# A change to a kernel

A Trainium2 kernel in raw Bass. Each change is traced through the code before it is run; then its result is given, and at the end why.

## The inputs

From the reference program:

~~~python
kernel_name = 'mk_sandwich_d1_jaxref_r8_128839'
_drawn_inputs = setup_inputs
def setup_inputs(seed: int=0):
    np.random.seed(seed)
    _w = jnp.asarray
    def _L0_attn_setup():
        import jax, jax.numpy as jnp
        import numpy as np
        INFTY_APPROX = 1e+30
        ROTARY_BASE = 10000.0
        ATTN_SCALE = 1.0 / 128.0
        def rope(x):
            T, D = (x.shape[-2], x.shape[-1])
            half = D // 2
            pos = jnp.arange(T, dtype=jnp.float32)[:, None]
            freqs = jnp.power(ROTARY_BASE, -jnp.arange(half, dtype=jnp.float32) / half)[None, :]
            rad = pos * freqs
            cos = jnp.cos(rad).astype(x.dtype)
            sin = jnp.sin(rad).astype(x.dtype)
            even, odd = jnp.split(x, 2, axis=-1)
            r_even = even * cos - odd * sin
            r_odd = even * sin + odd * cos
            return jnp.concatenate([r_even, r_odd], axis=-1)
        key = jax.random.key(seed)
        ks = jax.random.split(key, 5)
        B, T, M, H, D = (2, 256, 256, 16, 128)
        stddev = M ** (-0.5)
        return {'x': jax.random.normal(ks[0], (B, T, M), dtype=jnp.float32), 'wq': stddev * jax.random.normal(ks[1], (M, H, D), dtype=jnp.float32), 'wk': stddev * jax.random.normal(ks[2], (M, H, D), dtype=jnp.float32), 'wv': stddev * jax.random.normal(ks[3], (M, H, D), dtype=jnp.float32), 'wo': stddev * jax.random.normal(ks[4], (H, D, M), dtype=jnp.float32)}
    _L0_attn_in = _L0_attn_setup()
    def _L0_ffn_setup():
        import jax, jax.numpy as jnp
        import numpy as np
        ALPHA = 1.702
        LIMIT = 7.0
        TOP_K = 4
        B, S, H = (1, 128, 256)
        E, D = (16, 256)
        key = jax.random.key(seed)
        ks = jax.random.split(key, 7)
        s = 0.02
        return {'hidden_states': jax.random.normal(ks[0], (B, S, H), dtype=jnp.float32), 'router_weight': jax.random.normal(ks[1], (E, H), dtype=jnp.float32) * s, 'router_bias': jax.random.normal(ks[2], (E,), dtype=jnp.float32) * s, 'gate_up_proj': jax.random.normal(ks[3], (E, H, 2 * D), dtype=jnp.float32) * s, 'gate_up_proj_bias': jax.random.normal(ks[4], (E, 2 * D), dtype=jnp.float32) * s, 'down_proj': jax.random.normal(ks[5], (E, D, H), dtype=jnp.float32) * s, 'down_proj_bias': jax.random.normal(ks[6], (E, H), dtype=jnp.float32) * s}
    _L0_ffn_in = _L0_ffn_setup()
    _d = {'L0_attn_x': _L0_attn_in['x'], 'L0_attn_wq': _L0_attn_in['wq'], 'L0_attn_wk': _L0_attn_in['wk'], 'L0_attn_wv': _L0_attn_in['wv'], 'L0_attn_wo': _L0_attn_in['wo'], 'L0_ffn_router_weight': _L0_ffn_in['router_weight'], 'L0_ffn_router_bias': _L0_ffn_in['router_bias'], 'L0_ffn_gate_up_proj': _L0_ffn_in['gate_up_proj'], 'L0_ffn_gate_up_proj_bias': _L0_ffn_in['gate_up_proj_bias'], 'L0_ffn_down_proj': _L0_ffn_in['down_proj'], 'L0_ffn_down_proj_bias': _L0_ffn_in['down_proj_bias']}
    _x0 = _d['L0_attn_x']
    _d['L0_attn_x'] = jax.random.normal(jax.random.fold_in(jax.random.key(seed), 1), (4, 256, 256), dtype=_x0.dtype)
    del _x0
    return _d
def setup_inputs(seed=0):
    import zlib
    import numpy as np
    out = dict(_drawn_inputs(seed))
    spreads = {}
    factors = {}
    for name, (base, spread) in spreads.items():
        noise = np.random.default_rng([zlib.crc32(name.encode()), seed]).standard_normal(out[name].shape)
        drawn = base * np.exp(spread * noise) if base else spread * noise
        out[name] = jnp.asarray(drawn.astype(out[name].dtype))
    for name, factor in factors.items():
        out[name] = (out[name] * factor).astype(out[name].dtype)
    return out
~~~

## The kernel

This version passes the check below. Parts that the changes do not touch are left out, as marked.

~~~python
from contextlib import ExitStack
import numpy as np
import concourse.bass as bass
from concourse import mybir
F32 = mybir.dt.float32
F32R = mybir.dt.float32r
ALU = mybir.AluOpType
ACT = mybir.ActivationFunctionType
AX_X = mybir.AxisListType.X
P = 128
B, T, M = 4, 256, 256
H, D = 16, 128
E, DF, TOP = 16, 256, 4
N = B * T
KM = M // P
TILES = N // P
HALF = N // 2
GROUPS = H // 2
PAIRS = 2 * B
QK_CHUNKS = 8
LEAD = 4
EPS = 1e-5
NEG = -1e30
ALPHA, LIMIT = 1.702, 7.0
SENTINEL = -3.0e38
FILL = 3.0e38
def pair_head(p):
    return (p // 2) % 2
def pair_batch(p):
    return 2 * (p // 4) + p % 2
def block_kernel(nc, x_d, wq_d, wk_d, wv_d, wo_d, rw_d, rb_d, gu_d, gub_d, dn_d, dnb_d,
                 rope_cos_d, rope_sin_d, mask_d, ident_d, out_d):
    ctx = ExitStack()
    with ctx:
        def sb(name, shape, dt=F32):
            return ctx.enter_context(nc.sbuf_tensor(name, shape, dt))
        def sem(name):
            return ctx.enter_context(nc.semaphore(name))
        x = sb("x", [P, TILES, M])
        xn = sb("xn", [P, TILES, M])
        xT_h = sb("xT_h", [P, KM, N], F32R)
        xT_l = sb("xT_l", [P, KM, N], F32R)
        attn = sb("attn", [P, TILES, M])
        moe = sb("moe", [P, TILES, M])
# ... lines 45 to 54 left out
        minus_half = sb("minus_half", [P, 2])
        raw_qk = [sb(f"raw_qk{a}", [P, 2, KM, D]) for a in range(2)]
        qk_h = [sb(f"qk_h{a}", [P, 2, KM, D], F32R) for a in range(2)]
        qk_l = [sb(f"qk_l{a}", [P, 2, KM, D], F32R) for a in range(2)]
        raw_v = sb("raw_v", [P, KM, 2 * D])
        wv_h = sb("wv_h", [P, KM, 2 * D], F32R)
        wv_l = sb("wv_l", [P, KM, 2 * D], F32R)
        raw_o = [sb(f"raw_o{a}", [P, M]) for a in range(2)]
        wo_h = [sb(f"wo_h{a}", [P, M], F32R) for a in range(2)]
        wo_l = [sb(f"wo_l{a}", [P, M], F32R) for a in range(2)]
        qkT = sb("qkT", [P, 2, 4, HALF])
        V = sb("V", [P, B, 2, 2 * D])
# ... lines 67 to 75 left out
        oT_l = sb("oT_l", [P, 2, T], F32R)
        raw_gu = sb("raw_gu", [P, KM, 2 * DF])
        gu_h = [sb(f"gu_h{r}", [P, KM, 2, P], F32R) for r in range(2)]
        gu_l = [sb(f"gu_l{r}", [P, KM, 2, P], F32R) for r in range(2)]
        raw_dn = sb("raw_dn", [P, 2, M])
        dn_h = sb("dn_h", [P, 2, M], F32R)
        dn_l = sb("dn_l", [P, 2, M], F32R)
        gub_rows = sb("gub_rows", [2 * E, 2 * P])
        gate_bias = sb("gate_bias", [P, 2 * E])
        up_bias = sb("up_bias", [P, 2 * E])
        dnb = sb("dnb", [E, M])
        gate = sb("gate", [P, 2, HALF])
        glu = sb("glu", [P, 2, HALF])
        up = sb("up", [P, 2, HALF])
        act = sb("act", [P, 2, HALF])
        actT_h = sb("actT_h", [P, 2, N], F32R)
        actT_l = sb("actT_l", [P, 2, N], F32R)
        rw = sb("rw", [E, M])
        rwT_h = sb("rwT_h", [P, KM, E], F32R)
        rwT_l = sb("rwT_l", [P, KM, E], F32R)
        rb = sb("rb", [E, 1])
        logitsT = sb("logitsT", [E, N])
        logits = sb("logits", [P, TILES, E + 8])
        best = sb("best", [P, TILES, 8])
        marked = sb("marked", [P, TILES, E + 8])
        chosen = sb("chosen", [P, TILES, E])
        shifted = sb("shifted", [P, TILES, E])
        expo = sb("expo", [P, TILES, E])
        weight = sb("weight", [P, TILES, E])
        wsum = sb("wsum", [P, TILES])
        wrec = sb("wrec", [P, TILES])
        route = sb("route", [P, TILES, E])
        routeT = sb("routeT", [E, N])
        bank = [ctx.enter_context(nc.psum_tensor(f"bank{i}", [P, 512], F32)) for i in range(8)]
        ps_qk = bank[0:2]
        ps_s, ps_pT, ps_oT, ps_v = bank[2:6]
        ps_r = bank[6:8]
        ps_gu = [bank[0:2], bank[2:4]]
        ps_dn = [bank[4:6], bank[6:8]]
        XT_BANKS = [bank[i] for i in (2, 3, 4, 6, 0, 1, 4, 5)]
        dma_x = [sem(f"dma_x{u}") for u in range(4)]
        dma_ident = sem("dma_ident")
        dma_rope = sem("dma_rope")
        dma_mask = sem("dma_mask")
        dma_small = sem("dma_small")
        dma_qk = [sem(f"dma_qk{a}") for a in range(2)]
        dma_v = sem("dma_v")
        dma_o = [sem(f"dma_o{a}") for a in range(2)]
        dma_gu = sem("dma_gu")
        dma_dn = sem("dma_dn")
        dma_out = sem("dma_out")
        pool_const = sem("pool_const")
        pool_rstd = sem("pool_rstd")
        pool_shift = sem("pool_shift")
        pool_sin = sem("pool_sin")
        pool_qk = [sem(f"pool_qk{a}") for a in range(2)]
        pool_v = sem("pool_v")
        pool_o = [sem(f"pool_o{a}") for a in range(2)]
        pool_gu = [sem(f"pool_gu{r}") for r in range(2)]
        pool_dn = sem("pool_dn")
        pool_act = sem("pool_act")
        act_norm = sem("act_norm")
        act_x = sem("act_x")
        act_moe = sem("act_moe")
        act_xT = sem("act_xT")
        act_logits = sem("act_logits")
        act_swap = sem("act_swap")
        act_exp = sem("act_exp")
        act_pT = sem("act_pT")
        act_v = sem("act_v")
        act_oT = sem("act_oT")
        act_qk = [sem(f"act_qk{a}") for a in range(2)]
# ... lines 148 to 155 left out
        dve_var = sem("dve_var")
        dve_xT = sem("dve_xT")
        dve_cos = sem("dve_cos")
        dve_rope = sem("dve_rope")
# ... lines 160 to 163 left out
        dve_attn = sem("dve_attn")
        dve_small = sem("dve_small")
        dve_route = sem("dve_route")
        dve_routeT = sem("dve_routeT")
# ... lines 168 to 172 left out
        pe_xT = sem("pe_xT")
# ... lines 174 to 183 left out
        pe_dnb = sem("pe_dnb")
        pe_gu = sem("pe_gu")
        pe_dn = sem("pe_dn")
        def halves_first(e):
            return isinstance(e, int) and e in (0, E - 1)
        def step_rc(e, q):
            return (q % 2, q // 2) if halves_first(e) else (q // 2, q % 2)
        NORMS = ([("x", u) for u in range(4)] + [("a", 0), ("a", 1), ("b", 0), ("b", 1), ("a", 2), ("a", 3), ("b", 2), ("b", 3)]
                 + [("moe", u) for u in range(4)])
        APPLIED = [n for n in NORMS if n[0] != "a"]
        V_CHUNK = {2: (0, 2), 3: (0, 3), 6: (1, 0), 7: (1, 1)}
# ... lines 195 to 203 left out
        def _(sp):
            def load_x(u):
                sp.dma_start(x[:, 2 * u:2 * u + 2, :], x_rows[:, 2 * u:2 * u + 2, :]).then_inc(dma_x[u], 16)
            def load_qk(a, g):
                sp.dma_start(raw_qk[a][:, 0, :, :], wq_cols[2 * g + a]).then_inc(dma_qk[a], 16)
                sp.dma_start(raw_qk[a][:, 1, :, :], wk_cols[2 * g + a]).then_inc(dma_qk[a], 16)
            def load_v(g):
                sp.dma_start(raw_v[:, :, :], wv_cols[g]).then_inc(dma_v, 16)
            def load_o(a, g):
                sp.dma_start(raw_o[a][:, :], wo_d[2 * g + a]).then_inc(dma_o[a], 16)
# ... lines 214 to 243 left out
            with sp.Fori(1, E) as e:
                sp.wait_ge(pool_gu[0], e)
                sp.wait_ge(pool_gu[1], e)
                sp.dma_start(raw_gu[:, :, :], gu_rows[e]).then_inc(dma_gu, 16)
                sp.wait_ge(pool_dn, e)
                sp.dma_start(raw_dn[:, :, :], dn_rows[e]).then_inc(dma_dn, 16)
            for u in range(4):
                sp.wait_ge(dve_out, u + 1)
                sp.dma_start(out_rows[:, 2 * u:2 * u + 2, :], xn[:, 2 * u:2 * u + 2, :]).then_inc(dma_out, 16)
            sp.wait_ge(dma_out, 16 * 4)
        @block.gpsimd
        def _(pool):
# ... lines 256 to 259 left out
            def power(kind, u):
                n = NORMS.index((kind, u))
                cols = slice(2 * n, 2 * n + 2)
                pool.wait_ge(dve_var, n + 1)
                pool.tensor_tensor(rstd[:, cols], var_eps[:, cols], minus_half[:, :], ALU.pow).then_inc(pool_rstd, 1)
                pool.wait_ge(pool_rstd, n + 1)
                pool.tensor_tensor(shift[:, cols], minus_mean[:, cols], rstd[:, cols], ALU.mult).then_inc(pool_shift, 1)
            def low(out, raw, high, ready, n, done):
                pool.wait_ge(ready, n)
                pool.tensor_tensor(out, raw, high.bitcast(F32), ALU.subtract).then_inc(done, 1)
            def low_qk(a, g):
                low(qk_l[a][:, :, :, :], raw_qk[a][:, :, :, :], qk_h[a][:, :, :, :], act_qk[a], g + 1, pool_qk[a])
            def low_v(g):
                low(wv_l[:, :, :], raw_v[:, :, :], wv_h[:, :, :], act_wv, g + 1, pool_v)
            def low_o(a, g):
                low(wo_l[a][:, :], raw_o[a][:, :], wo_h[a][:, :], act_wo[a], g + 1, pool_o[a])
            def times_sine(n, w):
                pool.wait_ge(act_swap, n + 1)
                v = by_sin[:, w, :].rearrange("p (b t) -> p b t", b=2)
                pool.tensor_tensor(v, v, rope_sin[:, :].unsqueeze(1).broadcast_to([P, 2, T]), ALU.mult).then_inc(pool_sin, 1)
            def slot(g, p, last):
                if not (last and p >= QK_CHUNKS - LEAD):
                    times_sine(QK_CHUNKS * g + p + LEAD, p % 2)
                if p == 1:
                    low_o(1, g)
                if not last:
                    if p == 2:
                        low_qk(0, g + 1)
                    if p == 4:
                        low_qk(1, g + 1)
                    if p == 5:
                        low_v(g + 1)
                    if p == 7:
                        low_o(0, g + 1)
            power("x", 0)
            power("x", 1)
            low_qk(0, 0)
            power("x", 2)
            low_qk(1, 0)
            power("x", 3)
            pool.wait_ge(dma_rope, 32)
            for n in range(LEAD):
                times_sine(n, n % 2)
                if n == 1:
                    low_v(0)
            low_o(0, 0)
            with pool.Fori(0, GROUPS - 1) as g:
                for p in range(PAIRS):
                    slot(g, p, False)
            for p in range(PAIRS):
                slot(GROUPS - 1, p, True)
            def gu_view(r):
                return raw_gu[:, :, :].rearrange("p k (d s) -> p k s d", s=2)[:, :, :, r * P:(r + 1) * P]
            def low_gu(r, e):
                low(gu_l[r][:, :, :, :], gu_view(r), gu_h[r][:, :, :, :], act_gu[r], e + 1, pool_gu[r])
            def low_dn(e):
                low(dn_l[:, :, :], raw_dn[:, :, :], dn_h[:, :, :], act_dn, e + 1, pool_dn)
            low_gu(0, 0)
            for kind, u in NORMS[4:12]:
                power(kind, u)
                if (kind, u) == ("a", 0):
                    low_gu(1, 0)
                if (kind, u) == ("a", 1):
                    low_dn(0)
            def low_act(e, q):
                r, c = step_rc(e, q)
                pool.wait_ge(act_act, 4 * e + q + 1)
                pool.tensor_tensor(actT_l[:, r, c * HALF:(c + 1) * HALF], act[:, q % 2, :],
                                   actT_h[:, r, c * HALF:(c + 1) * HALF].bitcast(F32),
                                   ALU.subtract).then_inc(pool_act, 1)
            def expert(e):
                low_gu(1, e)
                low_gu(0, e + 1)
                low_act(e, 0)
                low_act(e, 1)
                low_dn(e)
                low_act(e, 2)
                low_act(e, 3)
# ... lines 338 to 352 left out
        def _(sc):
            def copy(out, in_):
                return sc.activation(out, in_, ACT.Copy)
            def high_qk(a, g, free=True):
                sc.wait_ge(dma_qk[a], 32 * g + 32)
                if free:
                    sc.wait_ge(pe_qk, QK_CHUNKS * g - 2 + 2 * a)
                copy(qk_h[a][:, :, :, :], raw_qk[a][:, :, :, :]).then_inc(act_qk[a], 1)
            def high_v(g, free=True):
                sc.wait_ge(dma_v, 16 * g + 16)
                if free:
                    sc.wait_ge(pe_v, 4 * g)
                copy(wv_h[:, :, :], raw_v[:, :, :]).then_inc(act_wv, 1)
            def high_o(a, g, free=True):
                sc.wait_ge(dma_o[a], 16 * g + 16)
                if free:
                    sc.wait_ge(pe_r, PAIRS * g - (0 if a else 2))
                copy(wo_h[a][:, :], raw_o[a][:, :]).then_inc(act_wo[a], 1)
            def swap(n, w):
                sc.wait_ge(dve_cos, n + 1)
                sc.wait_ge(dve_rope, n - 1) if not (isinstance(n, int) and n < 2) else None
                copy(by_sin[0:64, w, :], ps_qk[w][64:128, :])
                copy(by_sin[64:128, w, :], ps_qk[w][0:64, :]).then_inc(act_swap, 1)
            def softmax_exp(g, p):
                k = PAIRS * g + p
                sc.wait_ge(dve_max, k + 1)
                if not (isinstance(k, int) and k < 2):
                    sc.wait_ge(pe_pT, k - 1)
                for i, (lo, hi) in enumerate([(0, P), (P, P + T)]):
                    e = sc.activation(prob[:, p % 2, lo:hi], score[:, p % 2, lo:hi], ACT.Exp,
                                      bias=row_bias[:, p % 2, i:i + 1], scale=-1.0,
                                      accum_out=row_sum[:, p % 2, i:i + 1])
                e.then_inc(act_exp, 1)
            def values(m, b, free):
                sc.wait_ge(pe_v, m + 1)
                if free is not None:
                    sc.wait_ge(pe_oT, free)
                copy(V[:, b, :, :], ps_v[:, :].rearrange("p (s c) -> p s c", s=2)).then_inc(act_v, 1)
            def oT_high(g, p):
                k = PAIRS * g + p
                sc.wait_ge(pe_oT, k + 1)
                if not (isinstance(k, int) and k < 2):
                    sc.wait_ge(pe_r, k - 1)
                copy(oT_h[:, p % 2, :], ps_oT[:, 0:T]).then_inc(act_oT, 1)
            def probT_out(g, p):
                sc.wait_ge(pe_pT, PAIRS * g + p + 1)
                copy(probT[:, :], ps_pT[:, 0:P + T]).then_inc(act_pT, 1)
            def slot(g, p, first, last):
                if not (first and p == 0):
                    oT_high(g - (p == 0), (p - 1) % PAIRS)
                if not (last and p == PAIRS - 1):
                    softmax_exp(g + (p == PAIRS - 1), (p + 1) % PAIRS)
                probT_out(g, p)
                if not (last and p >= QK_CHUNKS - LEAD):
                    swap(QK_CHUNKS * g + p + LEAD, p % 2)
                if p in V_CHUNK and not (last and V_CHUNK[p][0]):
                    dg, b = V_CHUNK[p]
                    free = None if first and not dg else PAIRS * (g + dg - 1) + 4 * (b // 2) + 2 + b % 2 + 1
                    values(4 * (g + dg) + b, b, free)
                if p == 1:
                    high_o(1, g, not first)
                if not last:
                    if p == 2:
                        high_qk(0, g + 1)
                    if p == 4:
                        high_qk(1, g + 1)
                    if p == 5:
                        high_v(g + 1)
                    if p == 7:
                        high_o(0, g + 1)
            def normalise(kind, u, out, src, each_tile=None):
                n = NORMS.index((kind, u))
                sc.wait_ge(pool_shift, n + 1)
                for i in range(2):
                    m = sc.activation(out[:, 2 * u + i, :], src[:, 2 * u + i, :], ACT.Identity,
                                      bias=shift[:, 2 * n + i:2 * n + i + 1], scale=rstd[:, 2 * n + i:2 * n + i + 1])
                    if each_tile is not None:
                        m.then_inc(each_tile, 1)
                if each_tile is None:
                    m.then_inc(act_norm, 1)
            def shift_x(u):
                n = NORMS.index(("a", u))
                sc.wait_ge(pool_shift, n + 1)
                for i in range(2):
                    m = sc.activation(x[:, 2 * u + i, :], x[:, 2 * u + i, :], ACT.Identity, bias=shift[:, 2 * n + i:2 * n + i + 1])
                m.then_inc(act_x, 1)
            def xT_high(n, bank_of):
                sc.wait_ge(pe_xT, n + 1)
                c = (n % 4) * T
                copy(xT_h[:, :, c:c + T], bank_of[:, :].rearrange("p (k t) -> p k t", k=KM)).then_inc(act_xT, 1)
            normalise("x", 0, xn, x)
            high_qk(0, 0, False)
            normalise("x", 1, xn, x)
            xT_high(0, XT_BANKS[0])
            xT_high(1, XT_BANKS[1])
            high_qk(1, 0, False)
            normalise("x", 2, xn, x)
            swap(0, 0)
            normalise("x", 3, xn, x)
            swap(1, 1)
            high_v(0, False)
            xT_high(2, XT_BANKS[2])
            swap(2, 0)
            xT_high(3, XT_BANKS[3])
            swap(3, 1)
            high_o(0, 0, False)
            values(0, 0, None)
            softmax_exp(0, 0)
            values(1, 1, None)
            for p in range(PAIRS):
                slot(0, p, True, False)
            with sc.Fori(1, GROUPS - 1) as g:
                for p in range(PAIRS):
                    slot(g, p, False, False)
            def gu_view(r):
                return raw_gu[:, :, :].rearrange("p k (d s) -> p k s d", s=2)[:, :, :, r * P:(r + 1) * P]
            def high_gu(r, e, free=True):
                sc.wait_ge(dma_gu, 16 * e + 16)
                if free:
                    sc.wait_ge(pe_gu, 3 if isinstance(e, int) and e == 1 and r == 0 else 4 * e - 2 + 2 * r)
                for k in range(KM):
                    c = copy(gu_h[r][:, k, :, :], gu_view(r)[:, k, :, :])
                c.then_inc(act_gu[r], 1)
            def high_dn(e, free=True):
                sc.wait_ge(dma_dn, 16 * e + 16)
                if free:
                    sc.wait_ge(pe_dn, 4 * e)
                copy(dn_h[:, :, :], raw_dn[:, :, :]).then_inc(act_dn, 1)
            for p in range(4):
                slot(GROUPS - 1, p, False, True)
            for p in range(4, PAIRS):
                oT_high(GROUPS - 1, p - 1)
                if p == 4:
                    softmax_exp(GROUPS - 1, p + 1)
                probT_out(GROUPS - 1, p)
                if p + 2 < PAIRS:
                    softmax_exp(GROUPS - 1, p + 2)
                if p in (4, 6):
                    high_gu((p - 4) // 2, 0, False)
                if p == 7:
                    high_dn(0, False)
            oT_high(GROUPS - 1, PAIRS - 1)
            def gelu(e, q, first):
                s = 4 * e + q
                sc.wait_ge(dve_gate, s + 1)
                if not (first and q < 2):
                    sc.wait_ge(dve_act, s - 1)
                sc.activation(glu[:, q % 2, :], gate[:, q % 2, :], ACT.Gelu_apprx_sigmoid).then_inc(act_glu, 1)
            def act_high(e, q, first):
                s = 4 * e + q
                r, c = step_rc(e, q)
                sc.wait_ge(dve_act, s + 1)
                if not first:
                    sc.wait_ge(pe_dn, 4 * (e - 1) + 2 * c + 2)
                copy(actT_h[:, r, c * HALF:(c + 1) * HALF], act[:, q % 2, :]).then_inc(act_act, 1)
            def expert(e):
                high_gu(1, e)
                gelu(e, 0, False)
                gelu(e, 1, False)
                high_gu(0, e + 1)
                act_high(e, 0, False)
                gelu(e, 2, False)
                act_high(e, 1, False)
                high_dn(e)
                act_high(e, 2, False)
                gelu(e, 3, False)
                act_high(e, 3, False)
            normalise("b", 0, xn, x)
            xT_high(4, XT_BANKS[4])
            normalise("b", 1, xn, x)
            xT_high(5, XT_BANKS[5])
            normalise("b", 2, xn, x)
            normalise("b", 3, xn, x)
            xT_high(6, XT_BANKS[6])
            xT_high(7, XT_BANKS[7])
            gelu(0, 0, True)
            act_high(0, 0, True)
            gelu(0, 1, True)
            act_high(0, 1, True)
            for c in range(2):
                sc.wait_ge(pe_logitsT, c + 1)
                sc.activation(logitsT[:, c * HALF:(c + 1) * HALF], bank[6 + c][0:E, :], ACT.Identity,
                              bias=rb[:, 0:1]).then_inc(act_logits, 1)
            high_gu(0, 1)
            gelu(0, 2, True)
            sc.wait_ge(dve_small, 8)
            sc.activation(expo[:, :, :], shifted[:, :, :], ACT.Exp).then_inc(act_small, 1)
            act_high(0, 2, True)
# ... lines 541 to 551 left out
            for u in range(4):
                normalise("moe", u, moe, moe, act_moe)
        @block.vector
        def _(dve):
            steps = [0]
            def chain(ins):
                steps[0] += 1
                ins.then_inc(dve_stat, 1)
                dve.wait_ge(dve_stat, steps[0])
            def row_stats(src, kind, u):
                n = NORMS.index((kind, u))
                tiles = slice(2 * u, 2 * u + 2)
                for t in (2 * u, 2 * u + 1):
                    s = dve.bn_stats(stats[:, t, :], src[:, t, :])
                chain(s)
                for t in (2 * u, 2 * u + 1):
                    s = dve.bn_aggr(mean_var[:, t, :], stats[:, t, :])
                chain(s)
                cols = slice(2 * n, 2 * n + 2)
                dve.tensor_scalar(minus_mean[:, cols], mean_var[:, tiles, 0], -1.0, None, ALU.mult)
                dve.tensor_scalar(var_eps[:, cols], mean_var[:, tiles, 1], EPS, None, ALU.add).then_inc(dve_var, 1)
            def xT_low(n):
                dve.wait_ge(act_xT, n + 1)
                c = (n % 4) * T
                dve.tensor_tensor(xT_l[:, :, c:c + T], XT_BANKS[n][:, :].rearrange("p (k t) -> p k t", k=KM),
                                  xT_h[:, :, c:c + T].bitcast(F32), ALU.subtract).then_inc(dve_xT, 1)
            for u in range(4):
                dve.wait_ge(dma_x[u], 16)
                row_stats(x, "x", u)
                if u == 2:
                    xT_low(0)
                    xT_low(1)
            def cosine(n, w):
                dve.wait_ge(pe_qk, n + 1)
                if not (isinstance(n, int) and n < 2):
                    dve.wait_ge(dve_rope, n - 1)
                v = by_cos[:, w, :].rearrange("p (b t) -> p b t", b=2)
                dve.tensor_tensor(v, ps_qk[w][:, :].rearrange("p (b t) -> p b t", b=2),
                                  rope_cos[:, :].unsqueeze(1).broadcast_to([P, 2, T]), ALU.mult).then_inc(dve_cos, 1)
            def rotate(n, w, j, free):
                dve.wait_ge(pool_sin, n + 1)
                dve.wait_ge(dve_cos, n + 1)
                if free is not None:
                    dve.wait_ge(pe_s, free)
                dve.tensor_tensor(qkT[:, w, j, :], by_cos[:, w, :], by_sin[:, w, :], ALU.add).then_inc(dve_rope, 1)
            def await_scores(g, p):
                k = PAIRS * g + p
                dve.wait_ge(pe_s, k + 1)
                if not (isinstance(k, int) and k < 2):
                    dve.wait_ge(act_exp, k - 1)
                dve.memset(row_sum[:, p % 2, :], 0.0)
            def row_max(p):
                for i, (lo, hi) in enumerate([(0, P), (P, P + T)]):
                    m = dve.tensor_tensor_reduce(score[:, p % 2, lo:hi], ps_s[:, lo:hi], mask[:, P:T] if i == 0 else mask[:, :],
                                                 -1.0 / D, FILL, ALU.add, ALU.min, row_bias[:, p % 2, i:i + 1])
                m.then_inc(dve_max, 1)
            def normalise_prob(g, p):
                k = PAIRS * g + p
                dve.wait_ge(act_exp, k + 1)
                dve.reciprocal(row_rec[:, p % 2, :], row_sum[:, p % 2, :]).then_inc(dve_rec, 1)
                dve.wait_ge(dve_rec, k + 1)
                for i, (lo, hi) in enumerate([(0, P), (P, P + T)]):
                    m = dve.tensor_scalar(prob[:, p % 2, lo:hi], prob[:, p % 2, lo:hi], row_rec[:, p % 2, i:i + 1],
                                          None, ALU.mult)
                m.then_inc(dve_norm, 1)
            def oT_low(g, p):
                dve.wait_ge(act_oT, PAIRS * g + p + 1)
                dve.tensor_tensor(oT_l[:, p % 2, :], ps_oT[:, 0:T], oT_h[:, p % 2, :].bitcast(F32),
                                  ALU.subtract).then_inc(dve_oT, 1)
            def add_attn(g, p):
                dve.wait_ge(pe_r, PAIRS * g + p + 1)
                b = pair_batch(p)
                v = attn[:, 2 * b:2 * b + 2, :]
                dve.tensor_tensor(v, ps_r[b % 2][:, :].rearrange("p (s m) -> p s m", s=2), v, ALU.add).then_inc(dve_attn, 1)
            def slot(g, p, first, last):
                if not (last and p == PAIRS - 1):
                    await_scores(g + (p == PAIRS - 1), (p + 1) % PAIRS)
                    row_max((p + 1) % PAIRS)
                if not (first and p == 0):
                    oT_low(g - (p == 0), (p - 1) % PAIRS)
                if not (last and p > QK_CHUNKS - LEAD):
                    n, unit = QK_CHUNKS * g + p + LEAD - 1, (p + LEAD - 1) // 2
                    free = None if first and unit < 4 else PAIRS * g + 2 * unit - 6
                    rotate(n, (p + 1) % 2, unit % 4, free)
                if not (last and p >= QK_CHUNKS - LEAD):
                    cosine(QK_CHUNKS * g + p + LEAD, p % 2)
                if not (last and p == PAIRS - 1):
                    normalise_prob(g + (p == PAIRS - 1), (p + 1) % PAIRS)
                if not (first and p < 2) and pair_head((p - 2) % PAIRS):
                    add_attn(g - (p < 2), (p - 2) % PAIRS)
            dve.wait_ge(dma_rope, 32)
            for n in range(LEAD):
                cosine(n, n % 2)
                if n >= 1:
                    rotate(n - 1, (n - 1) % 2, (n - 1) // 2, None)
            xT_low(2)
            xT_low(3)
            await_scores(0, 0)
            dve.wait_ge(dma_mask, 16)
            row_max(0)
            normalise_prob(0, 0)
            dve.wait_ge(pool_const, 3)
            for p in range(PAIRS):
                slot(0, p, True, False)
            with dve.Fori(1, GROUPS - 1) as g:
                for p in range(PAIRS):
                    slot(g, p, False, False)
            def attn_stats(u):
                dve.wait_ge(dve_attn, 4 * (GROUPS - 1) + u + 1)
                row_stats(attn, "a", u)
            def residual(u):
                n = NORMS.index(("a", u))
                dve.wait_ge(pool_rstd, n + 1)
                for i in range(2):
                    m = dve.scalar_tensor_tensor(out=x[:, 2 * u + i, :], in0=attn[:, 2 * u + i, :],
                                                 scalar=rstd[:, 2 * n + i:2 * n + i + 1], in1=x[:, 2 * u + i, :],
                                                 op0=ALU.mult, op1=ALU.add)
                chain(m)
                row_stats(x, "b", u)
            def small_tables():
                dve.wait_ge(pe_small, 1)
                dve.tensor_copy(gate_bias[:, :], ps_v[:, 0:2 * E])
                dve.tensor_scalar(up_bias[:, :], ps_v[:, 2 * E:4 * E], 1.0, None, ALU.add)
                dve.tensor_copy(rwT_h[:, :, :], ps_v[:, 4 * E:6 * E].rearrange("p (k e) -> p k e", k=KM)).then_inc(dve_small, 1)
                dve.wait_ge(dve_small, 1)
                dve.tensor_tensor(rwT_l[:, :, :], ps_v[:, 4 * E:6 * E].rearrange("p (k e) -> p k e", k=KM),
                                  rwT_h[:, :, :].bitcast(F32), ALU.subtract).then_inc(dve_small, 1)
            for p in range(4):
                slot(GROUPS - 1, p, False, True)
# ... lines 681 to 703 left out
            attn_stats(2)
            xT_low(4)
            add_attn(GROUPS - 1, PAIRS - 1)
            attn_stats(3)
            xT_low(5)
            residual(2)
            residual(3)
            def router():
                dve.wait_ge(pe_logits, 1)
                dve.tensor_copy(logits[:, :, 0:E], bank[6][:, 0:TILES * E].rearrange("p (t e) -> p t e", e=E)).then_inc(dve_small, 1)
                dve.wait_ge(dve_small, 3)
                for t in range(TILES):
                    m = dve.max(best[:, t, :], logits[:, t, 0:E])
                m.then_inc(dve_small, 1)
                dve.wait_ge(dve_small, 4)
                dve.memset(best[:, :, TOP:8], SENTINEL).then_inc(dve_small, 1)
                dve.wait_ge(dve_small, 5)
                for t in range(TILES):
                    m = dve.match_replace(marked[:, t, :], best[:, t, :], logits[:, t, :], FILL)
                m.then_inc(dve_small, 1)
                dve.wait_ge(dve_small, 6)
                dve.tensor_tensor(chosen[:, :, :], marked[:, :, 0:E], logits[:, :, 0:E], ALU.not_equal).then_inc(dve_small, 1)
                dve.tensor_tensor(shifted[:, :, :], logits[:, :, 0:E], best[:, :, 0:1].broadcast_to([P, TILES, E]),
                                  ALU.subtract).then_inc(dve_small, 1)
                dve.wait_ge(act_small, 1)
                dve.wait_ge(dve_small, 8)
                dve.tensor_tensor(weight[:, :, :], expo[:, :, :], chosen[:, :, :], ALU.mult).then_inc(dve_small, 1)
                dve.wait_ge(dve_small, 9)
                dve.tensor_reduce(wsum[:, :], weight[:, :, :], AX_X, ALU.add).then_inc(dve_small, 1)
                dve.wait_ge(dve_small, 10)
                dve.reciprocal(wrec[:, :], wsum[:, :]).then_inc(dve_small, 1)
                dve.wait_ge(dve_small, 11)
                dve.tensor_tensor(route[:, :, :], weight[:, :, :], wrec[:, :].unsqueeze(2).broadcast_to([P, TILES, E]),
                                  ALU.mult).then_inc(dve_route, 1)
            def turned_route():
                for c in range(2):
                    dve.wait_ge(pe_routeT, c + 1)
                    dve.tensor_copy(routeT[:, c * HALF:(c + 1) * HALF], bank[4 + c][0:E, :]).then_inc(dve_routeT, 1)
            def start_moe():
                for u in range(4):
                    dve.wait_ge(pe_dnb, u + 1)
                    dve.tensor_copy(moe[:, 2 * u:2 * u + 2, :], bank[4 + u][:, :].rearrange("p (s m) -> p s m", s=2)).then_inc(dve_moe, 1)
                dve.wait_ge(dve_moe, 4)
            def add_moe(e, c, batches=(0, 1)):
                for w in batches:
                    dve.wait_ge(pe_dn, 4 * e + 2 * c + w + 1)
                    if not (isinstance(e, int) and e == 0):
                        dve.wait_ge(dve_moe, 4 * e + 2 * c + w + 1)
                    for s in range(2):
                        t = 4 * c + 2 * w + s
                        m = dve.scalar_tensor_tensor(out=moe[:, t, :], in0=ps_dn[c][w][:, s * M:(s + 1) * M],
                                                     scalar=route[:, t, bass.ds(e, 1)], in1=moe[:, t, :],
                                                     op0=ALU.mult, op1=ALU.add)
                    m.then_inc(dve_moe, 1)
            def clamp(e, q, first):
                s = 4 * e + q
                r, _ = step_rc(e, q)
                dve.wait_ge(pe_gu, s + 1)
                if not (first and q < 2):
                    dve.wait_ge(act_glu, s - 1)
                dve.tensor_scalar(gate[:, q % 2, :], ps_gu[q % 2][0][:, :], gate_bias[:, bass.ds(2 * e + r, 1)], LIMIT,
                                  ALU.add, ALU.min).then_inc(dve_gate, 1)
                if not (first and q < 2):
                    dve.wait_ge(dve_act, s - 1)
                dve.tensor_scalar(up[:, q % 2, :], ps_gu[q % 2][1][:, :], up_bias[:, bass.ds(2 * e + r, 1)], 1.0 - LIMIT,
                                  ALU.add, ALU.max).then_inc(dve_up, 1)
            def gated(e, q, first):
                s = 4 * e + q
                dve.wait_ge(act_glu, s + 1)
                dve.wait_ge(dve_up, s + 1)
                if not (first and q < 2):
                    dve.wait_ge(pool_act, s - 1)
                dve.scalar_tensor_tensor(out=act[:, q % 2, :], in0=up[:, q % 2, :], scalar=1.0 + LIMIT,
                                         in1=glu[:, q % 2, :], op0=ALU.min, op1=ALU.mult).then_inc(dve_act, 1)
            def expert(e):
                for q in range(4):
                    clamp(e, q, False)
                    gated(e, q, False)
                    if q in (1, 2):
                        add_moe(e - 1, q - 1)
            clamp(0, 0, True)
            xT_low(6)
            xT_low(7)
            gated(0, 0, True)
            clamp(0, 1, True)
# ... lines 789 to 813 left out
            def finish(u):
                dve.wait_ge(act_x, u + 1)
                for t in (2 * u, 2 * u + 1):
                    dve.wait_ge(act_moe, t + 1)
                    m = dve.tensor_tensor(xn[:, t, :], moe[:, t, :], x[:, t, :], ALU.add)
                m.then_inc(dve_out, 1)
            for u in range(4):
# ... lines 821 to 828 left out
        def _(pe):
            def product(out, pairs, first=True, last=True):
                terms = [t for lh, ll, rh, rl in pairs for t in ((lh, rh), (lh, rl), (ll, rh))]
                for i, (lhs, rhs) in enumerate(terms):
                    m = pe.matmul(out, lhs, rhs, start=first and i == 0, stop=last and i == len(terms) - 1,
                                  skip_group_check=not (first and last))
                return m
            def turn_rows(kind, u, n):
                pe.wait_ge(act_norm, APPLIED.index((kind, u)) + 1)
                for s in range(2):
                    for k in range(KM):
                        m = pe.transpose(XT_BANKS[n][:, k * T + s * P:k * T + (s + 1) * P],
                                         xn[:, 2 * u + s, k * P:(k + 1) * P], ident[:, :])
                m.then_inc(pe_xT, 1)
            def qk_chunk(n, w, a, c, group, free):
                pe.wait_ge(pool_qk[a], group + 1)
                if free:
                    pe.wait_ge(act_swap, n - 1)
                cols = slice(c * HALF, (c + 1) * HALF)
                product(ps_qk[w][:, :], [(qk_h[a][:, w, k, :], qk_l[a][:, w, k, :], xT_h[:, k, cols], xT_l[:, k, cols])
                                         for k in range(KM)]).then_inc(pe_qk, 1)
            def v_chunk(m, b, group, free):
                pe.wait_ge(pool_v, group + 1)
                if free:
                    pe.wait_ge(act_v, m)
                for s in range(2):
                    cols = slice((2 * b + s) * P, (2 * b + s + 1) * P)
                    v = product(ps_v[:, s * T:(s + 1) * T], [(xT_h[:, k, cols], xT_l[:, k, cols], wv_h[:, k, :], wv_l[:, k, :])
                                                             for k in range(KM)])
                v.then_inc(pe_v, 1)
            def scores(g, p, free):
                j, o = p // 2, (p % 2) * T
                if p % 2 == 0:
                    pe.wait_ge(dve_rope, QK_CHUNKS * g + 2 * j + 2)
                if free:
                    pe.wait_ge(dve_max, PAIRS * g + p)
                pe.matmul(ps_s[:, 0:P], qkT[:, 0, j, o:o + P], qkT[:, 1, j, o:o + P], start=True, stop=True)
                pe.matmul(ps_s[:, P:P + T], qkT[:, 0, j, o + P:o + T], qkT[:, 1, j, o:o + T],
                          start=True, stop=True).then_inc(pe_s, 1)
            def turn_prob(g, p, free):
                pe.wait_ge(dve_norm, PAIRS * g + p + 1)
                if free:
                    pe.wait_ge(act_pT, PAIRS * g + p)
                for i in range(3):
                    m = pe.transpose(ps_pT[:, i * P:(i + 1) * P], prob[:, p % 2, i * P:(i + 1) * P], ident[:, :])
                m.then_inc(pe_pT, 1)
            def weigh_values(g, p, free):
                a, b = pair_head(p), pair_batch(p)
                pe.wait_ge(act_pT, PAIRS * g + p + 1)
                pe.wait_ge(act_v, 4 * g + b + 1)
                if free:
                    pe.wait_ge(dve_oT, PAIRS * g + p)
                pe.matmul(ps_oT[:, 0:T], V[:, b, 0, a * D:(a + 1) * D], probT[:, 0:T], start=True, stop=False,
                          skip_group_check=True)
                pe.matmul(ps_oT[:, P:T], V[:, b, 1, a * D:(a + 1) * D], probT[:, T:T + P], start=False, stop=True,
                          skip_group_check=True).then_inc(pe_oT, 1)
            def output_rows(g, p, first):
                a, b = pair_head(p), pair_batch(p)
                pe.wait_ge(dve_oT, PAIRS * g + p + 1)
                pe.wait_ge(pool_o[a], g + 1)
                if a == 0 and not (first and p < 2):
                    pe.wait_ge(dve_attn, 4 * g + 2 * (p // 4) + p % 2 - 1)
                for s in range(2):
                    m = product(ps_r[b % 2][:, s * M:(s + 1) * M],
                                [(oT_h[:, p % 2, s * P:(s + 1) * P], oT_l[:, p % 2, s * P:(s + 1) * P], wo_h[a][:, :], wo_l[a][:, :])],
                                first=(a == 0 and s == 0), last=(a == 1))
                m.then_inc(pe_r, 1)
            def slot(g, p, first, last):
                if not (last and p >= QK_CHUNKS - LEAD):
                    unit = (p + LEAD) // 2
                    qk_chunk(QK_CHUNKS * g + p + LEAD, p % 2, unit % 2, (unit // 2) % 2, g + (unit >= 4), True)
                early = last and p > QK_CHUNKS - LEAD
                if early and p < PAIRS - 2:
                    scores(g, p + 2, True)
                turn_prob(g, p, not (first and p == 0))
                if not (first and p == 0):
                    output_rows(g - (p == 0), (p - 1) % PAIRS, first and p != 0)
                if not early:
                    scores(g + (p >= PAIRS - 2), (p + 2) % PAIRS, True)
                if p in V_CHUNK and not (last and V_CHUNK[p][0]):
                    dg, b = V_CHUNK[p]
                    v_chunk(4 * (g + dg) + b, b, g + dg, True)
                weigh_values(g, p, not (first and p == 0))
            pe.wait_ge(dma_ident, 16)
            turn_rows("x", 0, 0)
            turn_rows("x", 1, 1)
            pe.wait_ge(pool_qk[0], 1)
            for b in range(2):
                pe.wait_ge(dve_xT, b + 1)
                cols = slice(b * T, (b + 1) * T)
                for w in range(2):
                    m = product(ps_qk[w][:, cols], [(qk_h[0][:, w, k, :], qk_l[0][:, w, k, :], xT_h[:, k, cols], xT_l[:, k, cols])
                                                    for k in range(KM)])
                    if b == 1:
                        m.then_inc(pe_qk, 1)
            turn_rows("x", 2, 2)
            qk_chunk(2, 0, 1, 0, 0, True)
            turn_rows("x", 3, 3)
            qk_chunk(3, 1, 1, 0, 0, True)
            v_chunk(0, 0, 0, False)
            scores(0, 0, False)
            v_chunk(1, 1, 0, True)
            pe.wait_ge(dve_xT, 4)
            scores(0, 1, True)
            for p in range(PAIRS):
                slot(0, p, True, False)
            with pe.Fori(1, GROUPS - 1) as g:
                for p in range(PAIRS):
                    slot(g, p, False, False)
            for p in range(PAIRS):
                slot(GROUPS - 1, p, False, True)
                if p == 4:
                    pe.wait_ge(act_v, 4 * GROUPS)
                    pe.wait_ge(dma_small, 64)
                    for s in range(2):
                        rows = gub_rows[:, :].rearrange("q (d s) -> q s d", s=2)[:, s, :]
                        pe.transpose(ps_v[:, s * 2 * E:(s + 1) * 2 * E], rows, ident[0:2 * E, 0:2 * E])
                    for k in range(KM):
                        m = pe.transpose(ps_v[:, (4 + k) * E:(5 + k) * E], rw[:, k * P:(k + 1) * P], ident[0:E, 0:E])
                    m.then_inc(pe_small, 1)
            output_rows(GROUPS - 1, PAIRS - 1, False)
            def gate_up(e, q, free):
                r, c = step_rc(e, q)
                pe.wait_ge(pool_gu[r], e + 1)
                if free:
                    pe.wait_ge(dve_up, 4 * e + q - 1)
                cols = slice(c * HALF, (c + 1) * HALF)
                for w in range(2):
                    m = product(ps_gu[q % 2][w][:, :],
                                [(gu_h[r][:, k, w, :], gu_l[r][:, k, w, :], xT_h[:, k, cols], xT_l[:, k, cols])
                                 for k in range(KM)])
                m.then_inc(pe_gu, 1)
            def down(e, c):
                if c == 0:
                    pe.wait_ge(pool_dn, e + 1)
                if halves_first(e):
                    pe.wait_ge(pool_act, 4 * e + 2 * c + 2)
                else:
                    pe.wait_ge(pool_act, 4 * e + c + 3)
                for w in range(2):
                    pe.wait_ge(dve_moe, 4 * e + 2 * c + w + 1)
                    for s in range(2):
                        t = 4 * c + 2 * w + s
                        cols = slice(t * P, (t + 1) * P)
                        m = product(ps_dn[c][w][:, s * M:(s + 1) * M],
                                    [(actT_h[:, r, cols], actT_l[:, r, cols], dn_h[:, r, :], dn_l[:, r, :]) for r in range(2)])
                    m.then_inc(pe_dn, 1)
            def expert(e):
                for q in range(4):
                    gate_up(e, q, True)
                    if q in (1, 2):
                        down(e - 1, q - 1)
            turn_rows("b", 0, 4)
            turn_rows("b", 1, 5)
            pe.wait_ge(dve_xT, 6)
            gate_up(0, 0, False)
            pe.wait_ge(dve_small, 2)
            turn_rows("b", 2, 6)
            turn_rows("b", 3, 7)
            gate_up(0, 1, False)
            pe.wait_ge(dve_xT, 8)
            for c in range(2):
                cols = slice(c * HALF, (c + 1) * HALF)
                product(bank[6 + c][0:E, :], [(rwT_h[:, k, :], rwT_l[:, k, :], xT_h[:, k, cols], xT_l[:, k, cols])
                                              for k in range(KM)]).then_inc(pe_logitsT, 1)
            gate_up(0, 2, True)
            pe.wait_ge(act_logits, 2)
            for t in range(TILES):
                m = pe.transpose(bank[6][:, t * E:(t + 1) * E], logitsT[:, t * P:(t + 1) * P], ident[0:E, 0:E])
            m.then_inc(pe_logits, 1)
            gate_up(0, 3, True)
            gate_up(1, 0, True)
            pe.wait_ge(dve_route, 1)
            for t in range(TILES):
                m = pe.transpose(bank[4 + t // 4][0:E, (t % 4) * P:(t % 4 + 1) * P], route[:, t, :], ident[:, :])
                if t % 4 == 3:
                    m.then_inc(pe_routeT, 1)
            gate_up(1, 1, True)
            pe.wait_ge(dve_routeT, 2)
            for t in range(TILES):
                m = pe.matmul(bank[4 + t // 2][:, (t % 2) * M:(t % 2 + 1) * M], routeT[:, t * P:(t + 1) * P], dnb[:, :],
                              start=True, stop=True)
                if t % 2 == 1:
                    m.then_inc(pe_dnb, 1)
            down(0, 0)
            gate_up(1, 2, True)
            down(0, 1)
            gate_up(1, 3, True)
            with pe.Fori(2, E - 1) as e:
                expert(e)
            for q in range(4):
                gate_up(E - 1, q, True)
                if q < 2:
                    down(E - 2, q)
            down(E - 1, 0)
            down(E - 1, 1)
_INS = ["L0_attn_x", "L0_attn_wq", "L0_attn_wk", "L0_attn_wv", "L0_attn_wo", "L0_ffn_router_weight", "L0_ffn_router_bias",
        "L0_ffn_gate_up_proj", "L0_ffn_gate_up_proj_bias", "L0_ffn_down_proj", "L0_ffn_down_proj_bias"]
def _tables():
    half = D // 2
    freqs = np.power(np.float32(10000.0), -np.arange(half, dtype=np.float32) / np.float32(half)).astype(np.float32)
    rad = (freqs[:, None] * np.arange(T, dtype=np.float32)[None, :]).astype(np.float32)
    cos, sin = np.cos(rad).astype(np.float32), np.sin(rad).astype(np.float32)
    mask = np.zeros((P, T), np.float32)
    mask[:, P:] = np.where(np.arange(P)[None, :] > np.arange(P)[:, None], np.float32(NEG), np.float32(0.0))
    return {
        "rope_cos": np.concatenate([cos, cos], 0),
# ... lines 1036 to 1039 left out
def kernel(**inputs):
# ... lines 1041 to 1045 left out
    for name, a in {**given, **_tables()}.items():
        arrays[f"in_{name}_dram"] = a
        args.append(nc.dram_tensor(f"in_{name}_dram", a.shape, mybir.dt.from_np(a.dtype), kind="ExternalInput").ap())
    args.append(nc.dram_tensor("out_0_dram", (B, T, M), F32, kind="ExternalOutput").ap())
# ... lines 1050 to 1053 left out
~~~

## The check

Each version is built for the chip and then run in the instruction-level simulator with its race detector on. The run must end, and the outputs must be finite and agree with the reference within bounds. A version can fail by a data race, a semaphore race, a deadlock, NaN or inf, wrong values, a read of memory that it has not written, or a refusal by the build. The simulator fills memory that was never written with NaN and refuses most reads of bytes that still belong to an earlier tile.

## Change 1, to the kernel above

~~~diff
--- before.py
+++ after.py
@@ -297,11 +297,10 @@
             power("x", 2)
             low_qk(1, 0)
             power("x", 3)
+            low_v(0)
             pool.wait_ge(dma_rope, 32)
             for n in range(LEAD):
                 times_sine(n, n % 2)
-                if n == 1:
-                    low_v(0)
             low_o(0, 0)
             with pool.Fori(0, GROUPS - 1) as g:
                 for p in range(PAIRS):
@@ -447,18 +446,18 @@
             xT_high(1, XT_BANKS[1])
             high_qk(1, 0, False)
             normalise("x", 2, xn, x)
+            high_v(0, False)
+            normalise("x", 3, xn, x)
             swap(0, 0)
-            normalise("x", 3, xn, x)
+            xT_high(2, XT_BANKS[2])
             swap(1, 1)
-            high_v(0, False)
-            xT_high(2, XT_BANKS[2])
+            values(0, 0, None)
+            xT_high(3, XT_BANKS[3])
             swap(2, 0)
-            xT_high(3, XT_BANKS[3])
             swap(3, 1)
+            values(1, 1, None)
             high_o(0, 0, False)
-            values(0, 0, None)
             softmax_exp(0, 0)
-            values(1, 1, None)
             for p in range(PAIRS):
                 slot(0, p, True, False)
             with sc.Fori(1, GROUPS - 1) as g:
@@ -644,8 +643,8 @@
                 cosine(n, n % 2)
                 if n >= 1:
                     rotate(n - 1, (n - 1) % 2, (n - 1) // 2, None)
-            xT_low(2)
-            xT_low(3)
+                    if n < 3:
+                        xT_low(n + 1)
             await_scores(0, 0)
             dve.wait_ge(dma_mask, 16)
             row_max(0)
@@ -922,12 +921,13 @@
                     if b == 1:
                         m.then_inc(pe_qk, 1)
             turn_rows("x", 2, 2)
+            v_chunk(0, 0, 0, False)
             qk_chunk(2, 0, 1, 0, 0, True)
             turn_rows("x", 3, 3)
             qk_chunk(3, 1, 1, 0, 0, True)
-            v_chunk(0, 0, 0, False)
+            v_chunk(1, 1, 0, True)
+            pe.wait_ge(dve_xT, 4)
             scores(0, 0, False)
-            v_chunk(1, 1, 0, True)
             pe.wait_ge(dve_xT, 4)
             scores(0, 1, True)
             for p in range(PAIRS):
@@ -980,8 +980,14 @@
                         down(e - 1, q - 1)
             turn_rows("b", 0, 4)
             turn_rows("b", 1, 5)
-            pe.wait_ge(dve_xT, 6)
-            gate_up(0, 0, False)
+            pe.wait_ge(pool_gu[0], 1)
+            for b in range(2):
+                pe.wait_ge(dve_xT, 5 + b)
+                cols = slice(b * T, (b + 1) * T)
+                for w in range(2):
+                    m = product(ps_gu[0][w][:, cols], [(gu_h[0][:, k, w, :], gu_l[0][:, k, w, :], xT_h[:, k, cols], xT_l[:, k, cols])
+                                                       for k in range(KM)])
+            m.then_inc(pe_gu, 1)
             pe.wait_ge(dve_small, 2)
             turn_rows("b", 2, 6)
             turn_rows("b", 3, 7)
~~~

### Trace

1. The hunks in order.
- Pool: `low_v(0)` moves ahead of `pool.wait_ge(dma_rope, 32)` and the `times_sine` loop (wv_l, raw_v, wv_h, act_wv, pool_v).
- ACT head: `high_v(0)`, the swaps, `xT_high(2)`, `xT_high(3)`, `values(0)`, `values(1)` and `high_o` are reordered (by_sin, xT_h, V, wv_h; banks 0, 1, 4, 5, 6).
- DVE head: `xT_low(2)` and `xT_low(3)` move into the cosine/rotate loop at n = 1 and n = 2 (xT_l, banks 4 and 6, dve_xT).
- PE head: `v_chunk(0)` moves before `qk_chunk(2)`, `v_chunk(1)` before `scores(0,0)`, and a `dve_xT` 4 wait is added before the scores (bank 5, bank 2).
- PE MoE: `gate_up(0, 0, False)` becomes a loop over b with two column halves in `ps_gu[0]` (banks 0 and 1, gu_h[0], gu_l[0], dve_xT 5 and 6, pe_gu).

2. Pool hunk. Does moving `low_v(0)` forward make a cycle? It waits `act_wv` >= 1, raised by `high_v(0, False)`, which ACT now runs after `normalise("x", 2, ...)`. That needs pool_shift 3, produced by `power("x", 2)`, before `low_v(0)` on Pool. `power("x", 3)` also precedes it and waits dve_var 4 and Pool's own pool_rstd 4. DVE reaches that through `xT_low(0)` and `xT_low(1)`, whose act_xT 1 and 2 come early on ACT. The Pool side closes. The SP lines that issue `load_v(0)` are left out, so when dma_v rises is not visible.

3. ACT, DVE and PE heads, by semaphore values.
- PE: chunks 0 and 1 give pe_qk 2 after dve_xT 2. `turn_rows("x", 2, 2)` waits act_norm 3. `v_chunk(0)` waits pool_v 1 and reads columns 0..255, covered by dve_xT 1. It writes bank 5, which none of the XT banks 2, 3, 4, 6 of the first phase is.
- ACT: after `normalise("x", 3, ...)` (act_norm 4), `swap(0, 0)` waits dve_cos 1. `xT_high(2)` waits pe_xT 3. `swap(1, 1)` waits dve_cos 2. `values(0, 0, None)` waits pe_v 1.
- DVE at n = 1: `cosine(1)`, then `rotate(0)` on pool_sin 1 (from act_swap 1), then `xT_low(2)` on act_xT 3. ACT produces that without needing anything later from DVE.
- PE: `qk_chunk(2)` waits act_swap 1, which implies dve_cos 1, so bank 0 has been read by both. `turn_rows("x", 3, 3)` follows.
- DVE at n = 2: `cosine(2)` on pe_qk 3 and dve_rope 1, `rotate(1)` on pool_sin 2, `xT_low(3)` on act_xT 4. ACT's `xT_high(3)` follows `values(0)` and waits pe_xT 4; both PE events are upstream.
- Then `qk_chunk(3)` on act_swap 2, `cosine(3)` on pe_qk 4 and dve_rope 2, `swap(2)` on dve_cos 3, `swap(3)` on dve_cos 4, and `v_chunk(1)` on act_v 1, giving pe_v 2 for `values(1)`.
No cycle appears in these values.

4. Are buffers safe in that head? `swap(2, 0)` rewrites by_sin[0] after dve_rope 1, so rotate(0) has read it. `v_chunk(1)` rewrites bank 5 after act_v 1, so `values(0)` has read it; its columns 256..511 come under dve_xT 2. `scores(0,0)` writes bank 2, whose xT readers ended with dve_xT 1, and needs dve_rope 2. Bank 4 and bank 6 are read by ACT and then DVE under act_xT, and the wait `pe.wait_ge(dve_xT, 4)` covers both before PE reuses them. `softmax_exp(0, 0)` still waits dve_max 1. The repeated `dve_xT` wait is redundant. The head holds.

5. The new MoE block: are operands and indices right? For e = 0 `halves_first` holds, so `step_rc(0, 0)` is (0, 0): r = 0, columns 0..511. The new block covers columns 0..255 and 256..511, uses `gu_h[0]`, waits `pool_gu[0]` 1 as `gate_up` did, and raises pe_gu once, so that count stays 1. All names exist, and each output half is 256 fp32 columns of one bank. Each half opens with `start`; the first half's group is finished before the second half's start clears the bits, so its sums are not lost.

6. Are the output banks free at b = 0? `ps_gu = [bank[0:2], bank[2:4]]`, so `ps_gu[0][0]` is bank 0 and `ps_gu[0][1]` is bank 1. XT_BANKS is banks (2, 3, 4, 6, 0, 1, 4, 5), so `turn_rows("b", 0, 4)` fills bank 0 and `turn_rows("b", 1, 5)` fills bank 1. The latter writes `k * T + s * P` for k, s in 0..1: columns 0..511, the whole bank.
Readers of bank 1 are `xT_high(5, XT_BANKS[5])` on ACT (act_xT 6) and `xT_low(5)` on DVE, which reads `XT_BANKS[n][:, :]` and raises dve_xT to 6.

At b = 0 PE waits only `pe.wait_ge(dve_xT, 5 + b)`, that is dve_xT 5, the finish of `xT_low(4)`. That frees bank 0. The w = 1 product then writes bank 1 columns 0..255, with dve_xT 6 not yet awaited. The removed line `pe.wait_ge(dve_xT, 6)` covered both banks.

7. Could another wait order that write after `xT_low(5)`? Printed DVE order is `xT_low(4)`, `add_attn(GROUPS - 1, PAIRS - 1)`, `attn_stats(3)`, `xT_low(5)`. So `xT_low(5)` starts later than the event PE waited for, behind several Vector instructions with semaphore waits between them. The other wait on PE is `pool_gu[0]` 1, produced by Pool's `low_gu(0, 0)` before `power("a", 0)`; it says nothing about bank 1's readers. On ACT, `xT_high(5)` follows `normalise("b", 1, ...)` and waits pe_xT 6; dve_xT 5 implies only act_xT 5, so that read is unordered too.

8. Does the head's analogous loop have the same trouble? There PE writes `ps_qk` in banks 0 and 1 while the XT tiles sit in banks 2 and 3, so no bank is shared. In the MoE phase XT tiles 4 and 5 sit in the very output banks.

9. Consequence. PE writes bank 1 with nothing ordering it against the ACT and DVE reads. The Trainium skill states that PE writing a bank and quadrant while ScalarE or VectorE reads it raises a collision, and that engines run independently without semaphores. Besides, `xT_low(5)` would subtract from partial gate/up products in place of the transposed rows, giving wrong xT_l; the race stands on every schedule, since no edge exists.

10. Weighing. The head reordering closes with its waits. The certain fault is the b = 0, w = 1 product into bank 1 before `xT_high(5)` and `xT_low(5)` have finished reading. Wrong values would follow, but the detector should meet the unordered access first. The forecast is a data race on PSUM bank 1.

Verdict before the run: it fails with a data race (chance of passing: 3 in 100).

### Result

The version failed with a data race.

~~~text
PsumBankConflict: PSUM bank conflict (core 0): Activation READ(bank1) and the earlier PE WRITE(bank1) both use PSUM bank 1, partitions 0-31, and nothing orders them: the earlier instruction is PE instruction #1648 and engine Activation is only synchronized with PE instructions through #1640.
Prior Instruction I-3090 :  PE Matmult out=[dt.float32@bank1_set:[[512, 128], [1, 256]]] in=[dt.float32r@xT_l_set:[[2048, 128], [1, 256]], dt.float32r@gu_h0_set+128:[[512, 128], [1, 128]]] start_tensor_calc=False stop_tensor_calc=False tile_size=(128, 128) tile_position=(0, 0) 
Current Instruction I-856 : ACT Activation wait:S[pe_xT]>=6 out=[dt.float32r@xT_h_set+256:[[2048, 128], [1024, 2], [1, 256]]] in=[dt.float32@bank1_set:[[512, 128], [1, 512]], 0, 1, 0] func=ActivationFunctionType.Copy  update:S[act_xT]++1
~~~

## Trying a fix

Step 6 found this fault: PE #1648 writes columns 0..255 of bank1 at b = 0, w = 1, while Activation, at pe_xT 6, is ordered only through #1640. Bank 1 needs dve_xT 6 before its first product; bank 0 needs only 5, so the early half product can stay.

~~~diff
--- before.py
+++ after.py
@@ -983,7 +983,7 @@
             pe.wait_ge(pool_gu[0], 1)
             for b in range(2):
-                pe.wait_ge(dve_xT, 5 + b)
                 cols = slice(b * T, (b + 1) * T)
                 for w in range(2):
+                    pe.wait_ge(dve_xT, 5 + max(b, w))
                     m = product(ps_gu[0][w][:, cols], [(gu_h[0][:, k, w, :], gu_l[0][:, k, w, :], xT_h[:, k, cols], xT_l[:, k, cols])
                                                        for k in range(KM)])
~~~

The waits become 5, 6, 6, 6. Count 6 follows xT_low(5), which itself waits act_xT 6, so both readers of bank 1 are finished. Bank 0 and columns 0..255 are ready at 5. Neither reader waits for the new products, so no cycle arises, and pe_gu still rises once. The remaining risk is a later fault that the stop at bank 1 hid; the later counts and banks appear unchanged. Chance of passing: 93 in 100.

The patched version passed the check.

The pass confirms that the pair on bank 1 is ordered and that nothing behind it fails the check; the patched version was not run on a chip. The patch cures the fault with no more order than bank 1 needs. It gives up the early start of the b = 0, w = 1 half, while w = 0 still starts at dve_xT 5. One wait for dve_xT 6 before the loop would also serve, but would give up both early halves.

## Why change 1 failed

The rule is that a TensorE write and a ScalarE or VectorE access to the same PSUM bank and 32-partition quadrant must be ordered one way or the other, and that a read of the old contents must be ordered before the write. It rests on the message and on the PSUM page of the Trainium skill. Before the change, `pe.wait_ge(dve_xT, 6)` stood ahead of every product of `gate_up(0, 0, False)` and so covered both banks. A chip would be exposed too: a collision, or tile 5 overwritten before it is read (not run).

The trace in hindsight. Step 6 decided it, and step 7 closed the other orderings, including that dve_xT 5 implies only act_xT 5. The result settles that the race is met at this spot. The head reordering of steps 2 to 4 also stands in the patched version, whose pass clears it in the simulator only. Step 2 left open when dma_v rises, which rests on left-out lines. The wrong values that steps 9 and 10 foretell need the product to land before the read, and only in columns 0..255 of bank 1; they were not run.

To carry over. When one wait that covered two PSUM banks is split into per-half waits, list which bank each half writes and who still reads it; splitting by columns does not split by bank.
